# A change to a kernel

A Trainium2 kernel in raw Bass for eight cores. Each change is traced through the code before it is run; then its result is given, and at the end why.

## The inputs

From the reference program:

~~~python
kernel_name = 'mk_xattn_seq_d2_seqx_r4_d8e294'
~~~

The reference program's inputs, by name, type and shape, before any split over the cores:

~~~text
x: float32 [8, 256, 512]
ctx_2048: float32 [8, 256, 512]
L0_xattn_Wq: float32 [32, 256]
L0_xattn_bq: float32 [32]
L0_xattn_Wk: float32 [32, 256]
L0_xattn_bk: float32 [32]
L0_xattn_Wv: float32 [256, 256]
L0_xattn_bv: float32 [256]
L1_xattn_ln1_w: float32 [512]
L1_xattn_ln1_b: float32 [512]
L1_xattn_ln2_w: float32 [512]
L1_xattn_ln2_b: float32 [512]
L1_xattn_maa_x: float32 [512]
L1_xattn_maa_w1: float32 [512, 160]
L1_xattn_maa_w2: float32 [5, 32, 512]
L1_xattn_maa_stack: float32 [1, 5, 512]
L1_xattn_time_decay: float32 [512]
L1_xattn_td_w1: float32 [512, 64]
L1_xattn_td_w2: float32 [64, 512]
L1_xattn_u: float32 [32, 16, 1]
L1_xattn_Wr: float32 [512, 512]
L1_xattn_Wk: float32 [512, 512]
L1_xattn_Wv: float32 [512, 512]
L1_xattn_Wg: float32 [512, 512]
L1_xattn_Wo: float32 [512, 512]
L1_xattn_gn_w: float32 [512]
L1_xattn_gn_b: float32 [512]
L1_xattn_ffn_maa_k: float32 [512]
L1_xattn_ffn_maa_r: float32 [512]
L1_xattn_Wfk: float32 [512, 512]
L1_xattn_Wfr: float32 [512, 512]
L1_xattn_Wfv: float32 [512, 512]
~~~

## The kernel

This version passes the check below. Parts that the changes do not touch are left out, as marked.

~~~python
from contextlib import ExitStack
import concourse.bass as bass
from concourse import mybir
ALU = mybir.AluOpType
ACT = mybir.ActivationFunctionType
AX_X = mybir.AxisListType.X
F32 = mybir.dt.float32
NCORES = 8
P = 128
TOK, E = 256, 512
NH = 2
T = TOK // NH
NT = E // P
DQ = 32
H, D = 32, 16
SL = E // P
G = D // SL
DM, DD = 32, 64
NMIX = 5
MIX_K, MIX_W, MIX_V, MIX_R, MIX_G = range(NMIX)
ROW = TOK + 1
HROW = T + 1
HT = T // 2
T1 = HT + 1
DVE_KV = 2
SROWS = 4
PAIR = 2
GP = 2
CROWS = GP * SL
NCH = SL * G // GP
NS = 6
EPS = 1e-5
LAST_COLS = 160
FILL = 128
VECS = ["ln1_w", "ln1_b", "maa_x", "time_decay", "u", "gn_w", "gn_b", "ln2_w", "ln2_b", "ffn_k", "ffn_r"]
IDENT0 = 0
BV0 = IDENT0 + P
VEC0 = BV0 + NH
MAA0 = VEC0 + len(VECS) * SL
CONST_W = MAA0 + NMIX * SL
HEADS_W = H + 2 * P
STATE_W = SL * D + 2 * SL
FRONT_BANKS = {(0, "xnT"): 0, (0, "w1"): 1, (0, "m2"): 2, (0, "m1"): 6, (0, "m0"): 0, (0, "m3"): 5, (0, "v0"): 1, (0, "v1"): 3, (0, "v2"): 4, (0, "v3"): 7,
               (0, "td1"): 2, (0, "spread0"): 1, (0, "td2"): 2, (0, "k0"): 6, (0, "spread1"): 3, (1, "xnT"): 0, (0, "spread2"): 4, (0, "spread3"): 6,
               (0, "k"): 1, (0, "w1b"): 6, (1, "w1"): 0, (0, "m4"): 6, (1, "m2"): 2, (1, "m0"): 0, (0, "r"): 7, (1, "v"): 4,
               (1, "m1"): 2, (1, "m3"): 0, (1, "k"): 3, (1, "td1"): 2, (1, "td2"): 0, (0, "g"): 6, (1, "r"): 2, (1, "m4"): 0, (1, "g"): 0, (0, "fk"): 0}
FRONT = list(FRONT_BANKS)
AT = {use: i for i, use in enumerate(FRONT)}
FILLS = {"load": 8, "shift": 4, "h": 2, "mix": 7}
_INS = ["wqk", "bqk", "ctx", "x", "wv", "consts", "heads", "state", "maa_w1", "maa_w2", "td_w1", "td_w2",
        "Wv", "Wk", "Wr", "Wg", "Wo", "Wfk", "Wfr", "Wfv"]
def xattn_rwkv_kernel(nc, io, out_dram):
    with ExitStack() as ctx:
        def sb(name, *shape):
            return ctx.enter_context(nc.sbuf_tensor(name, list(shape), F32))
        def sem(name):
            return ctx.enter_context(nc.semaphore(name))
        states = sb("states", P, NS, CROWS, T)
        pairs = sb("pairs", P, NCH, CROWS, T1)
        wqk = states[:, 0:1, :, :].rearrange("p b r t -> p (b r t)")[:, 0:NH * 2 * P].rearrange("p (c d) -> p c d", d=2 * P)
        bqk = sb("bqk", P, 2)
        wv = sb("wv", P, NH, TOK)
        consts = sb("consts", P, CONST_W)
        heads = sb("heads", P, HEADS_W)
        state_in = sb("state_in", P, STATE_W)
        maa_w1 = sb("maa_w1", P, SL, NMIX * DM)
# ... lines 67 to 75 left out
        maa_stack = consts[:, MAA0:MAA0 + NMIX * SL].rearrange("p (f s) -> p f s", s=SL)
# ... lines 77 to 79 left out
        eps_col = sb("eps_col", P, 1)
        half_neg = sb("half_neg", P, 1)
# ... lines 82 to 92 left out
        ln_stat, ln_mv, ln_var, ln_rstd = sb("ln_stat", P, NH, 6), sb("ln_mv", P, NH, 2), sb("ln_var", P, NH), sb("ln_rstd", P, NH)
        xa, sx = sb("xa", P, SL, ROW), sb("sx", P, SL, TOK)
# ... lines 95 to 121 left out
        bank = [ctx.enter_context(nc.psum_tensor(f"bank{i}", [P, 512], F32)) for i in range(8)]
# ... lines 123 to 128 left out
        FV_COLS = (slice(0, E - LAST_COLS), slice(E - LAST_COLS, E))
        q_bank, k_bank, out_bank, value_bank = bank[0], bank[1], (bank[4], bank[5]), (bank[6], bank[7])
        score_bank, attnT_bank = bank[2:6], bank[0:4]
        def slots(ps):
            return ps[:, :].rearrange("p (s t) -> p s t", t=T)
        def toks(h):
            return slice(h * T, (h + 1) * T)
        def halves(x):
            return x.rearrange("p s (m e) -> p s m e", e=2)
        def firsts(x):
            return halves(x)[:, :, :, 0]
        def seconds(x):
            return halves(x)[:, :, :, 1]
        w_qk, ctx_landed, w_bqk, w_v0, w_const, w_heads, w_state, w_mix = (sem(n) for n in [
            "w_qk", "ctx_landed", "w_bqk", "w_v0", "w_const", "w_heads", "w_state", "w_mix"])
        x_landed = [sem(f"x{c}_landed") for c in range(NH)]
        w_landed = {n: sem(f"{n}_landed") for n in ["Wv", "Wk", "Wr", "Wg", "Wo", "Wfk", "Wfr", "Wfv"]}
        spread_ready = sem("spread_ready")
        vrep_landed = [sem(f"vrep{gp}_landed") for gp in range(G // GP)]
        out_stored = sem("out_stored")
        consts_set = sem("consts_set")
        q_filled, k_filled, q_ready, k_ready_a, v0_filled, vT_ready = sem("q_filled"), sem("k_filled"), sem("q_ready"), sem("k_ready_a"), sem("v0_filled"), sem("vT_ready")
        scores_filled, max_ready, exp_ready, sum_inv_ready = sem("scores_filled"), sem("max_ready"), sem("exp_ready"), sem("sum_inv_ready")
        attn_ready, attnT_filled = sem("attn_ready"), sem("attnT_filled")
        attnT_ready = [sem(f"attnT{n}_ready") for n in range(NT)]
        attn_filled, x_mid_ready = sem("attn_filled"), sem("x_mid_ready")
        front_filled = sem("front_filled")
        stat_ready, mv_ready, lvar_ready, lrstd_ready, xn_ready = (sem(n) for n in ["stat_ready", "mv_ready", "lvar_ready", "lrstd_ready", "xn_ready"])
        xa_prev_ready = sem("xa_prev_ready")
        xa_ready, sx_ready, sx1_ready, sx1_scaled, xx1_ready = (sem(n) for n in ["xa_ready", "sx_ready", "sx1_ready", "sx1_scaled", "xx1_ready"])
        xx_ready, ha_ready, hb_ready = sem("xx_ready"), sem("ha_ready"), [sem(f"hb{h}_ready") for h in range(NH)]
        mixed = [sem(f"mixed{f}") for f in range(NMIX)]
        xm_ready = [sem(f"xm{f}_ready") for f in range(NMIX)]
        slot_mixed, xv_ready = sem("slot_mixed"), sem("xv_ready")
        tw_ready, rate_ready, decay_ready, first_decay_ready = sem("tw_ready"), sem("rate_ready"), sem("decay_ready"), sem("first_decay_ready")
        w_ready, pair_decay_ready, pair_decay0_ready = sem("w_ready"), sem("pair_decay_ready"), sem("pair_decay0_ready")
        k_ready, v_ready, k_second_ready = sem("k_ready"), sem("v_ready"), sem("k_second_ready")
        k_first0_ready, k_first_ready = sem("k_first0_ready"), sem("k_first_ready")
        gate_ready, gate_w_ready = sem("gate_ready"), sem("gate_w_ready")
        pool_kv_ready, added, pool_added = sem("pool_kv_ready"), sem("added"), sem("pool_added")
# ... lines 169 to 187 left out
        DRAINED = {"xnT": (xa_ready, SL), "w1": (ha_ready, 1), "w1b": (hb_ready[0], 1), "k0": (k_second_ready, 1), "r": (prod_ready, NCH),
# ... lines 189 to 191 left out
        KEYS_READY = (2, 3)
        def drained(h, use):
            if use == "k":
                return k_second_ready, KEYS_READY[h]
            if use == "v":
                return v_ready, SL + 1
            if h == 0 and use in ("v0", "v1", "v2", "v3"):
                return v_ready, int(use[1]) + 1
            if use == "m2":
                return (xm_ready[MIX_V], 1) if h > 0 else (slot_mixed, SL)
            if use == "w1" and h > 0:
                return hb_ready[1], 1
            s, per = DRAINED[use]
            return s, (h + 1) * per
        def front_bank(h, use):
            return bank[FRONT_BANKS[h, use]]
        def filled(h, use):
            return AT[h, use] + 1
        def buf(h, c):
            return (h * NCH + c) % NS
        def products_of(h, c):
            return states[:, c, :, :] if h * NCH + c < DVE_KV else products_now
        def decay_rows(n):
            return decay_bank[n % 2][:, 0:SROWS * T1].rearrange("p (a t) -> p a t", t=T1)
        def kv_operands(h, c):
            s, gp = divmod(c, G // GP)
            v_rows = vrep[:, gp * GP:(gp + 1) * GP, :, toks(h)].rearrange("p g s t -> p (g s) t")
            k_row = k_mod[:, s, toks(h)].unsqueeze(1).to_broadcast([P, CROWS, T])
            return products_of(h, c)[:, :, :], v_rows, k_row
        def add_operands(h, c):
            two = halves(products_of(h, c)[:, :, :])
            return pairs[:, c, :, 1:T1], two[:, :, :, 0], two[:, :, :, 1]
        block = ctx.enter_context(nc.Block())
        @block.sync
        def _(sp):
            def load(dst, src, s):
                sp.dma_start(dst, src).then_inc(s, 16)
            load(wqk, io["wqk"], w_qk)
            load(ctx_in[:], io["ctx"].rearrange("(c p) n -> p c n", p=P), ctx_landed)
            for c in range(NH):
                load(x_in[:, c, :], io["x"][c * P:(c + 1) * P, :], x_landed[c])
            load(bqk[:], io["bqk"], w_bqk)
            load(wv[:], io["wv"], w_v0)
            load(consts[:], io["consts"], w_const)
            load(state_in[:], io["state"], w_state)
            load(maa_w1[:], io["maa_w1"], w_mix)
            load(maa_w2a[:], io["maa_w2"][0:P, :, :], w_mix)
            load(maa_w2b, io["maa_w2"][P:P + DM, :, :], w_mix)
            load(td_w1[:], io["td_w1"], w_mix)
            load(td_w2, io["td_w2"], w_mix)
            for n in ["Wv", "Wk", "Wr"]:
                load(w_proj[n][:], io[n], w_landed[n])
            load(heads[:], io["heads"], w_heads)
            load(w_proj["Wg"][:], io["Wg"], w_landed["Wg"])
            load(w_tok["Wo"][:], io["Wo"], w_landed["Wo"])
            load(w_proj["Wfk"][:], io["Wfk"], w_landed["Wfk"])
            for n in ["Wfr", "Wfv"]:
                load(w_tok[n][:], io[n], w_landed[n])
            sp.wait_ge(v_ready, SL + 1)
            for g in range(G):
                for to in range(G):
                    sp.dma_start(vrep[H * to:H * (to + 1), g, :, toks(1)], v_sb[H * g:H * (g + 1), :, toks(1)]).then_inc(vrep_landed[g // GP], 16)
            for h in range(NH):
                for c, cols in enumerate(FV_COLS):
                    sp.wait_ge(out_ready, h * len(FV_COLS) + c + 1)
                    sp.dma_start(out_dram[toks(h), cols], x_res[:, h, cols]).then_inc(out_stored, 16)
            sp.wait_ge(out_stored, 16 * NH * len(FV_COLS))
        W_MIX = 16 * 5
        CONSTS_SET = 4
        @block.tensor
        def _(pe):
            mm = nc.tensor.matmul
            def fill(n, idle=fill_bank):
                for _ in range(n):
                    mm(idle[:, 0:FILL], ones[:, 0:P], ones[:, :], start=True, stop=True)
            def attention_values(m):
                pe.wait_ge(w_v0, 16)
                for c in range(NH):
                    last = mm(value_bank[m // 2][:, (m % 2) * TOK:(m % 2 + 1) * TOK], ctx_in[:, c, m * P:(m + 1) * P], wv[:, c, :], start=(c == 0), stop=(c == NH - 1))
                last.then_inc(v0_filled, 1)
            def attention_scores():
                pe.wait_ge(w_qk, 16)
                pe.wait_ge(ctx_landed, 16)
                for c in range(NH):
                    last = mm(k_bank[:, :], wqk[:, c, P:2 * P], ctx_in[:, c, :], start=(c == 0), stop=(c == NH - 1))
                last.then_inc(k_filled, 1)
                for c in range(NH):
                    pe.wait_ge(x_landed[c], 16)
                    last = mm(q_bank[:, :], wqk[:, c, 0:P], x_in[:, c, :], start=(c == 0), stop=(c == NH - 1))
                last.then_inc(q_filled, 1)
                attention_values(0)
                pe.wait_ge(q_ready, 1)
                pe.wait_ge(k_ready_a, 1)
                for n in range(NT):
                    rows = slice(n * DQ, (n + 1) * DQ)
                    mm(score_bank[n][:, :], q_rep[rows, n * P:(n + 1) * P], k_rep[rows, :], start=True, stop=True).then_inc(scores_filled, 1)
                for m in range(1, NT):
                    attention_values(m)
# ... lines 290 to 306 left out
            def attention_out_wide(h):
                for m in range(NT):
                    last = mm(out_bank[h][:, :], vT[:, m, toks(h)], exp_T[:, :, m * P:(m + 1) * P], start=(m == 0), stop=(m == NT - 1))
                last.then_inc(attn_filled, 1)
            def claim(h, use):
                ps = FRONT_BANKS[h, use]
                before = [u for u in FRONT[:AT[h, use]] if FRONT_BANKS[u] == ps]
                if before:
                    pe.wait_ge(*drained(*before[-1]))
                return bank[ps]
            def front_xnT(h):
                pe.wait_ge(xn_ready, h + 1)
                ps = slots(claim(h, "xnT"))
                for s in range(SL):
                    last = nc.tensor.transpose(ps[:, s, :], xn[:, h, s * P:(s + 1) * P], ident)
                last.then_inc(front_filled, 1)
            def front_w1_first():
                pe.wait_ge(w_mix, W_MIX)
                ps = claim(0, "w1")
                for s in range(SL):
                    pe.wait_ge(xx_ready, s + 1)
                    last = mm(ps[:, 0:T], maa_w1[:, s, 0:P], xx[:, s, :], start=(s == 0), stop=(s == SL - 1))
                last.then_inc(front_filled, 1)
            def front_w1_gate():
                ps = claim(0, "w1b")
                for s in range(SL):
                    last = mm(ps[DD:DD + DM, 0:T], maa_w1[:, s, P:NMIX * DM], xx[:, s, :], start=(s == 0), stop=(s == SL - 1))
                last.then_inc(front_filled, 1)
            def front_w1(h):
# ... lines 336 to 340 left out
                for s in range(SL):
                    last = mm(ps[DD:DD + DM, T:2 * T], maa_w1[:, s, P:NMIX * DM], xx1[:, s, :], start=(s == 0), stop=(s == SL - 1))
                last.then_inc(front_filled, 1)
            def mix(h, *group):
                if MIX_G in group:
                    pe.wait_ge(hb_ready[h], 1)
                else:
                    pe.wait_ge(ha_ready, h + 1)
                if h > 0:
                    pe.wait_ge(hb_ready[1], 1)
                ps = [slots(claim(h, f"m{f}")) for f in group]
                for s in range(SL):
                    for f, of in zip(group, ps):
                        lo = f * DM % P
                        w2, hid = (maa_w2a, h_a) if f * DM < P else (maa_w2b, h_b)
                        last = mm(of[:, s, :], w2[lo:lo + DM, s, :], hid[lo:lo + DM, toks(h)], start=True, stop=True)
                        if s == SL - 1:
                            last.then_inc(front_filled, 1)
            def first_values():
                pe.wait_ge(w_landed["Wv"], 16)
                for s in range(SL):
                    pe.wait_ge(xv_ready, s + 1)
                    for o in range(SL):
                        ps = claim(0, f"v{o}") if s == 0 else front_bank(0, f"v{o}")
                        last = mm(ps[:, 0:T], w_proj["Wv"][:, s, o, :], xm[MIX_V][:, s, :], start=(s == 0), stop=(s == SL - 1))
                        if s == SL - 1:
                            last.then_inc(front_filled, 1)
            def project(h, use, name, f, outs=range(SL), last_part=True):
                pe.wait_ge(w_landed[name], 16)
                pe.wait_ge(xm_ready[f], h + 1 if f != MIX_V else 1)
                ps = slots(claim(h, use))
                for o in outs:
                    for s in range(SL):
                        last = mm(ps[:, o, :], w_proj[name][:, s, o, :], xm[f][:, s, :], start=(s == 0), stop=(s == SL - 1))
                if last_part:
                    last.then_inc(front_filled, 1)
            def spread(g):
                pe.wait_ge(v_ready, SL)
                ps = claim(0, f"spread{g}")
                for to in range(G):
                    last = mm(ps[H * to:H * (to + 1), :], ident[:, H * g:H * (g + 1)], v_sb[:, :, toks(0)], start=True, stop=True)
                last.then_inc(front_filled, 1)
            def td_hidden(h):
                pe.wait_ge(xm_ready[MIX_W], h + 1)
                ps = claim(h, "td1")
                for s in range(SL):
                    last = mm(ps[0:DD, 0:T], td_w1[:, s, :], xm[MIX_W][:, s, :], start=(s == 0), stop=(s == SL - 1))
                last.then_inc(front_filled, 1)
            def td_out(h):
                pe.wait_ge(tw_ready, h + 1)
                ps = slots(claim(h, "td2"))
                for s in range(SL):
                    last = mm(ps[:, s, :], td_w2[:, s, :], tw[:, toks(h)], start=True, stop=True)
                last.then_inc(front_filled, 1)
            def wkv_bonus(h):
                pe.wait_ge(w_heads, 16)
                pe.wait_ge(v_ready, SL + 1)
                pe.wait_ge(bonus_cross_ready, h + 1)
                for s in range(SL):
                    last = mm(head_bank[:, 0:T + HT], head_sum, bonus[:, s, :], start=(s == 0), stop=(s == SL - 1))
                last.then_inc(bonus_filled, 1)
# ... lines 402 to 414 left out
            def wkv_bonus_out(h):
                pe.wait_ge(bonus_v_ready, 2 * (h + 1))
                mm(reduce_bank[:, :], ident, bonus_v[:, :, toks(h)], start=False, stop=False)
                mm(seconds(slots(reduce_bank)), ident, bonus_v2[:, :, :], start=False, stop=False)
# ... lines 419 to 423 left out
            def token_sum(ps, x, w, slots_of, first, last, cols=slice(0, E)):
                for s in slots_of:
                    done = mm(ps[:, cols], x[:, s], w[:, s, cols], start=(first and s == slots_of[0]), stop=(last and s == slots_of[-1]))
                return done
# ... lines 428 to 433 left out
            def back_bias(h, slots_of, cols=slice(0, E)):
                pe.wait_ge(w_landed["Wo"], 16)
                pe.wait_ge(gate_b_ready, (h + 1) * SL)
                token_sum(wo_bank, gate_b[:, :, toks(h)], w_tok["Wo"], slots_of, False, False, cols)
# ... lines 438 to 479 left out
            def back_fv(h, c, slots_of=range(SL)):
# ... lines 481 to 485 left out
                else:
                    pe.wait_ge(scanned, NH * NCH * GP)
                cols = FV_COLS[c]
                for s in slots_of:
# ... lines 490 to 501 left out
            attention_out_wide(1)
            front_xnT(0)
            fill(FILLS["shift"])
            front_w1_first()
            fill(FILLS["h"])
            mix(0, MIX_V, MIX_W, MIX_K, MIX_R)
            fill(FILLS["mix"])
            first_values()
            td_hidden(0)
            spread(0)
            td_out(0)
            project(0, "k0", "Wk", MIX_K, range(0, 1))
            spread(1)
            front_xnT(1)
            spread(2)
            spread(3)
            project(0, "k", "Wk", MIX_K, range(1, SL))
            front_w1_gate()
            front_w1(1)
            mix(0, MIX_G)
# ... lines 522 to 569 left out
        def _(dve):
            v = nc.vector
            def attention():
                dve.wait_ge(w_bqk, 16)
                dve.wait_ge(q_filled, 1)
                v.tensor_scalar(q_rep, q_bank[:, :], bqk[:, 0:1], None, ALU.add).then_inc(q_ready, 1)
                row_max(0)
                row_max(1)
                invert(0)
                row_max(2)
                invert(1)
                row_max(3)
                invert(2)
                attn_copy(0)
                invert(3)
                attn_copy(1)
                attn_copy(3)
            def row_max(n):
                dve.wait_ge(scores_filled, n + 1)
                v.tensor_reduce(neg_max[:, n:n + 1], score_bank[n][:, :], AX_X, ALU.max, negate=True).then_inc(max_ready, 1)
            def invert(n):
                dve.wait_ge(exp_ready, n + 1)
                v.reciprocal(sum_inv[:, n:n + 1], row_sum[:, n:n + 1]).then_inc(sum_inv_ready, 1)
            def attn_copy(n):
                dve.wait_ge(attnT_filled, n + 1)
                v.tensor_copy(exp_T[:, n, :], attnT_bank[n][:, :]).then_inc(attnT_ready[n], 1)
            def attention_residual(h):
                dve.wait_ge(w_const, 16)
                dve.wait_ge(attn_filled, h + 1)
                v.scalar_tensor_tensor(x_res[:, h, :], out_bank[h][:, :], bv[:, h:h + 1], x_in[:, h, :], ALU.add, ALU.add).then_inc(x_mid_ready, 1)
            def normalise(dst, h, mean, inv_std, done):
                v.tensor_scalar(dst[:, h, :].rearrange("p (s g h) -> p h g s", s=SL, g=G), x_res[:, h, :].rearrange("p (h g s) -> p h g s", s=SL, g=G),
                                mean, inv_std, ALU.subtract, ALU.mult).then_inc(done, 1)
            def front_ln(h):
                dve.wait_ge(x_mid_ready, h + 1)
                v.bn_stats(ln_stat[:, h, :], x_res[:, h, :]).then_inc(stat_ready, 1)
                dve.wait_ge(stat_ready, h + 1)
                v.bn_aggr(ln_mv[:, h, :], ln_stat[:, h, :]).then_inc(mv_ready, 1)
                dve.wait_ge(mv_ready, h + 1)
                v.tensor_scalar(ln_var[:, h:h + 1], ln_mv[:, h, 1:2], EPS, None, ALU.add).then_inc(lvar_ready, 1)
            def front_ln_apply(h):
                dve.wait_ge(lrstd_ready, h + 1)
                normalise(xn, h, ln_mv[:, h, 0:1], ln_rstd[:, h:h + 1], xn_ready)
            def front_tokens(h):
                dve.wait_ge(w_const, 16)
                dve.wait_ge(xa_prev_ready, 1)
                for s in range(SL):
                    now = xa[:, s, h * T + 1:(h + 1) * T + 1]
                    dve.wait_ge(xa_ready, s + 1)
                    v.tensor_tensor(sx[:, s, toks(h)], xa[:, s, h * T:(h + 1) * T], now, ALU.subtract).then_inc(sx_ready, 1)
                    dve.wait_ge(sx_ready, s + 1)
                    v.scalar_tensor_tensor(xx[:, s, :], sx[:, s, toks(h)], vecs["maa_x"][:, s:s + 1], now, ALU.mult, ALU.add).then_inc(xx_ready, 1)
            def mix(h, f):
                if h > 0:
                    dve.wait_ge(sx1_ready, 1)
                ps = slots(front_bank(h, f"m{f}"))
                dve.wait_ge(front_filled, filled(h, f"m{f}"))
                for s in range(SL):
                    v.scalar_tensor_tensor(ps[:, s, :], ps[:, s, :], maa_stack[:, f, s:s + 1], sx[:, s, toks(h)], ALU.add, ALU.mult).then_inc(mixed[f], 1)
                done = h + 1 if f != MIX_V else 1
                dve.wait_ge(mixed[f], done * SL)
                if (h, f) == (1, MIX_G):
                    dve.wait_ge(front_filled, filled(0, "g"))
                v.tensor_tensor(xm[f][:, :, :], ps, xa[:, :, h * T + 1:(h + 1) * T + 1], ALU.add).then_inc(xm_ready[f], 1)
            def mix_values():
                dve.wait_ge(front_filled, filled(0, "m2"))
                x, ps = xm[MIX_V], slots(front_bank(0, "m2"))
                for s in range(SL):
                    v.scalar_tensor_tensor(x[:, s, :], ps[:, s, :], maa_stack[:, MIX_V, s:s + 1], sx[:, s, toks(0)], ALU.add, ALU.mult).then_inc(slot_mixed, 1)
                    dve.wait_ge(slot_mixed, s + 1)
                    v.tensor_tensor(x[:, s, :], x[:, s, :], xa[:, s, 1:T + 1], ALU.add).then_inc(xv_ready, 1)
            def first_decay():
                dve.wait_ge(w_ready, 1)
                v.tensor_tensor(pair_decay[:, 0, 0, 1:T1], firsts(w_tok1[:, 0:1, toks(0)])[:, 0, :], seconds(w_tok1[:, 0:1, toks(0)])[:, 0, :], ALU.mult).then_inc(pair_decay0_ready, 1)
                dve.wait_ge(xm_ready[MIX_R], 1)
                dve.wait_ge(pair_decay0_ready, 1)
                v.tensor_copy(decay_rows(0), pair_decay[:, 0, 0, :].unsqueeze(1).to_broadcast([P, SROWS, T1])).then_inc(first_decay_ready, 1)
            def first_key():
                dve.wait_ge(w_ready, 1)
                dve.wait_ge(k_ready, 1)
                some = slice(0, 1)
                v.tensor_tensor(firsts(k_mod[:, some, toks(0)]), firsts(k_sb[:, some, toks(0)]), seconds(w_tok1[:, some, toks(0)]), ALU.mult).then_inc(k_first0_ready, 1)
            def decay_of_pairs(h):
                some = slice(1, SL) if h == 0 else slice(0, SL)
                dve.wait_ge(w_ready, 2 + h)
                v.tensor_tensor(pair_decay[:, h, some, 1:T1], firsts(w_tok1[:, some, toks(h)]), seconds(w_tok1[:, some, toks(h)]), ALU.mult).then_inc(pair_decay_ready, 1)
            def wkv_bonus(h):
                dve.wait_ge(k_ready, KEYS_READY[h])
                dve.wait_ge(front_filled, filled(h, "r"))
                if h > 0:
                    dve.wait_ge(bonus_filled, h)
                ps = slots(front_bank(h, "r"))
                dve.wait_ge(uk_ready, (h + 1) * SL)
                v.tensor_tensor(bonus[:, :, 0:T], ps, bonus[:, :, 0:T], ALU.mult).then_inc(bonus_ready, SL)
                v.tensor_tensor(bonus[:, :, T:T + HT], seconds(ps), firsts(k_sb[:, :, toks(h)]), ALU.mult).then_inc(bonus_cross_ready, 1)
# ... lines 665 to 684 left out
            def wkv_add(h, c):
                dve.wait_ge(kv_ready, c + 1)
                v.tensor_tensor(*add_operands(h, c), ALU.add).then_inc(added, 1)
# ... lines 688 to 752 left out
            def back_ln_apply(h):
                dve.wait_ge(lrstd2_ready, h + 1)
                dve.wait_ge(x1_ready, h + 1)
                normalise(xn2, h, ln2_mv[:, h, 0:1], ln2_rstd[:, h:h + 1], xn2_ready)
# ... lines 757 to 763 left out
            def back_first_keys():
# ... lines 765 to 767 left out
                for s in range(SL):
                    v.scalar_tensor_tensor(xk2[:, s, 1:T], slots(shift_bank)[:, s, 1:T], ffn_vecs[:, 0, s:s + 1], xc[:, s, 2:T + 1], ALU.mult, ALU.add).then_inc(xk2_ready, 1)
            def back_receptance(h):
                now = xc[:, :, h * T + 1:(h + 1) * T + 1]
                dve.wait_ge(sx2_ready, SL)
                for s in range(SL):
                    v.scalar_tensor_tensor(xr2[:, s, toks(h)], sx2[:, s, toks(h)], vecs["ffn_r"][:, s:s + 1], now[:, s, :], ALU.mult, ALU.add).then_inc(xr2_ready, 1)
            def back_out(h):
                dve.wait_ge(th_ffn_ready, h + 1)
                for c, cols in enumerate(FV_COLS):
                    n = h * len(FV_COLS) + c + 1
                    dve.wait_ge(fv_filled, n)
                    v.scalar_tensor_tensor(th_ffn[:, h, cols], th_ffn[:, h, cols], 1.0, fv_bank[c][:, 0:cols.stop - cols.start], ALU.add, ALU.mult).then_inc(gated_ffn, 1)
                    dve.wait_ge(gated_ffn, n)
                    v.scalar_tensor_tensor(x_res[:, h, cols], th_ffn[:, h, cols], 0.5, x_res[:, h, cols], ALU.mult, ALU.add).then_inc(out_ready, 1)
            v.memset(ones[:, :], 1.0).then_inc(consts_set, 1)
            v.memset(eps_col[:, :], EPS).then_inc(consts_set, 1)
            v.memset(half_neg[:, :], -0.5).then_inc(consts_set, 1)
            v.memset(pair_decay[:, :, :, 0:1], 0.0).then_inc(consts_set, 1)
            dve.wait_ge(consts_set, CONSTS_SET)
            attention()
            attention_residual(0)
            front_ln(0)
            front_ln_apply(0)
            attention_residual(1)
            front_tokens(0)
            front_ln(1)
# ... lines 795 to 859 left out
        def _(act):
            a = nc.scalar.activation
            def attention_inputs():
                act.wait_ge(consts_set, CONSTS_SET)
                a(wait_col[:, :], half_neg[:, :], ACT.Exp)
                act.wait_ge(w_bqk, 16)
                act.wait_ge(k_filled, 1)
                a(k_rep, k_bank[:, :], ACT.Identity, bias=bqk[:, 1:2]).then_inc(k_ready_a, 1)
            def attention_exp(n):
                act.wait_ge(max_ready, n + 1)
                a(exp_n[:, n, :], score_bank[n][:, :], ACT.Exp, bias=neg_max[:, n:n + 1], accum_out=row_sum[:, n:n + 1]).then_inc(exp_ready, 1)
            def value_copy(c):
                act.wait_ge(v0_filled, 2 * c + 2)
                a(vT[:, 2 * c:2 * c + 2, :].rearrange("p m c -> p (m c)"), value_bank[c][:, :], ACT.Copy).then_inc(vT_ready, 1)
            def attn_copy(n):
                act.wait_ge(attnT_filled, n + 1)
                a(exp_T[:, n, :], attnT_bank[n][:, :], ACT.Copy).then_inc(attnT_ready[n], 1)
            def front_prev():
                act.wait_ge(w_state, 16)
                a(xa[:, :, 0], prev_att, ACT.Copy).then_inc(xa_prev_ready, 1)
            def front_xa(h):
                act.wait_ge(front_filled, filled(h, "xnT"))
                ps = slots(front_bank(h, "xnT"))
                for s in range(SL):
                    a(xa[:, s, h * T + 1:(h + 1) * T + 1], ps[:, s, :], ACT.Identity, bias=vecs["ln1_b"][:, s:s + 1], scale=vecs["ln1_w"][:, s:s + 1]).then_inc(xa_ready, 1)
            def front_h(h):
                act.wait_ge(front_filled, filled(h, "w1"))
                ps = front_bank(h, "w1")
                a(h_a[:, toks(h)], ps[:, 0:T], ACT.Tanh).then_inc(ha_ready, 1)
                if h > 0:
                    a(h_b[:, toks(h)], ps[DD:DD + DM, T:2 * T], ACT.Tanh).then_inc(hb_ready[1], 1)
            def front_h_gate():
                act.wait_ge(front_filled, filled(0, "w1b"))
                a(h_b[:, toks(0)], front_bank(0, "w1b")[DD:DD + DM, 0:T], ACT.Tanh).then_inc(hb_ready[0], 1)
            def td_hidden(h):
                act.wait_ge(front_filled, filled(h, "td1"))
                a(tw[:, toks(h)], front_bank(h, "td1")[0:DD, 0:T], ACT.Tanh).then_inc(tw_ready, 1)
            def td_rate(h, s):
                act.wait_ge(front_filled, filled(h, "td2"))
                if h > 0:
                    act.wait_ge(w_ready, 2)
                a(rate[:, s, :], slots(front_bank(h, "td2"))[:, s, :], ACT.Exp, bias=vecs["time_decay"][:, s:s + 1]).then_inc(rate_ready, 1)
            def td_token(h, some):
                act.wait_ge(rate_ready, h * SL + some.stop)
                a(w_tok1[:, some, toks(h)], rate[:, some, :], ACT.Exp, scale=-1.0).then_inc(w_ready, 1)
            def td_decay(h, s):
# ... lines 906 to 909 left out
                if n >= 2:
                    act.wait_ge(scanned, (n - 1) * (G // GP) * GP)
                a(decay_rows(n), pair_decay[:, h, s, :].unsqueeze(1).to_broadcast([P, SROWS, T1]), ACT.Copy).then_inc(decay_ready, 1)
            def shift_scale():
                act.wait_ge(sx1_ready, 1)
                for s in range(SL):
                    a(xx1[:, s, :], sx[:, s, toks(1)], ACT.Copy, scale=vecs["maa_x"][:, s:s + 1]).then_inc(sx1_scaled, 1)
            def evacuate(h, use, dst, ready):
                act.wait_ge(front_filled, filled(h, use))
                a(dst[:, :, toks(h)], slots(front_bank(h, use)), ACT.Copy).then_inc(ready, 1)
            def spread(g):
                act.wait_ge(front_filled, filled(0, f"spread{g}"))
                a(vrep[:, g, :, toks(0)], slots(front_bank(0, f"spread{g}")), ACT.Copy).then_inc(spread_ready, 1)
            def first_values():
                for o in range(SL):
                    act.wait_ge(front_filled, filled(0, f"v{o}"))
                    a(v_sb[:, o, toks(0)], front_bank(0, f"v{o}")[:, 0:T], ACT.Copy).then_inc(v_ready, 1)
# ... lines 927 to 931 left out
            def front_gate(h):
                act.wait_ge(front_filled, filled(h, "g"))
                a(gate[:, :, toks(h)], slots(front_bank(h, "g")), ACT.Silu).then_inc(gate_ready, 1)
# ... lines 935 to 942 left out
            def wkv_finish(h):
                act.wait_ge(reduced, (h + 1) * SL)
                for q in range(0, SL, PAIR):
                    a(y[:, q:q + PAIR, toks(h)], slots(reduce_bank)[:, q:q + PAIR, :], ACT.Copy).then_inc(y_ready, PAIR)
            def back_x1(h):
                act.wait_ge(stat2_ready, h + 1)
                a(x_res[:, h, :], wo_bank[:, :], ACT.Copy).then_inc(x1_ready, 1)
# ... lines 950 to 954 left out
            def bring_sqrt():
                a(wait_col[:, :], eps_col[:, :], ACT.Sqrt)
            def back_gstd(h):
                act.wait_ge(var_filled, h + 1)
                a(rstd[:, toks(h)], var_of, ACT.Sqrt, bias=eps_col[:, 0:1]).then_inc(gstd_ready, 1)
# ... lines 960 to 974 left out
            def back_scale_shift():
                act.wait_ge(xk2_ready, SL)
                for s in range(SL):
                    a(xr2[:, s, 1:T], slots(shift_bank)[:, s, 1:T], ACT.Copy, scale=ffn_vecs[:, 1, s:s + 1]).then_inc(xr2_scaled, 1)
# ... lines 979 to 997 left out
            def back_th(h):
                act.wait_ge(fr_filled, h + 1)
                act.wait_ge(weighted, NH)
                a(th_ffn[:, h, :], fr_bank[h][:, :], ACT.Tanh, scale=0.5).then_inc(th_ffn_ready, 1)
            attention_inputs()
            attention_exp(0)
            attention_exp(1)
            value_copy(0)
            attention_exp(2)
            attention_exp(3)
            value_copy(1)
            attn_copy(2)
            front_prev()
            front_xa(0)
            front_h(0)
            first_values()
            td_hidden(0)
            spread(0)
            td_rate(0, 0)
            td_token(0, slice(0, 1))
# ... lines 1018 to 1066 left out
        @block.gpsimd
        def _(pool):
            g_ = nc.gpsimd
            def ln_power(h, var, rstd_col, lvar_s, lrstd_s):
                pool.wait_ge(lvar_s, h + 1)
                g_.tensor_tensor(rstd_col[:, h:h + 1], var[:, h:h + 1], half_neg[:, 0:1], ALU.pow).then_inc(lrstd_s, 1)
            def row0_first():
                g_.tensor_copy(pairs[:, :, :, 0], state0.rearrange("p (c r) -> p c r", r=CROWS)).then_inc(row0_ready, 1)
            def row0(c):
                pool.wait_ge(prod_ready, c + 2)
                g_.tensor_copy(pairs[:, c:c + 2, :, 0], pairs[:, c:c + 2, :, HT]).then_inc(row0_ready, 1)
            def keys(h):
                some = slice(1, SL) if h == 0 else slice(0, SL)
                pool.wait_ge(k_ready, KEYS_READY[h])
                pool.wait_ge(w_ready, 2 + h)
                g_.tensor_tensor(firsts(k_mod[:, some, toks(h)]), firsts(k_sb[:, some, toks(h)]), seconds(w_tok1[:, some, toks(h)]), ALU.mult).then_inc(k_first_ready, 1)
            def products(h, c):
                s, gp = divmod(c, G // GP)
                if h == 0 and s == 0:
                    pool.wait_ge(k_first0_ready, 1)
                    pool.wait_ge(k_second_ready, 1)
                else:
                    pool.wait_ge(k_first_ready, h + 1)
                    pool.wait_ge(k_second_ready, KEYS_READY[h])
                if h == 0:
                    pool.wait_ge(spread_ready, GP * (gp + 1))
                else:
                    pool.wait_ge(vrep_landed[gp], 16 * GP * G)
# ... lines 1095 to 1103 left out
            def ffn_scales():
                for i, n in enumerate(["ffn_k", "ffn_r"]):
                    g_.tensor_tensor(ffn_vecs[:, i, :], vecs[n], vecs["ln2_w"], ALU.mult).then_inc(ffn_vecs_ready, 1)
            def first_token():
                pool.wait_ge(xc_ready, 1 + SL)
                g_.tensor_tensor(ffn_first[:, 0, :], xc[:, :, 0], xc[:, :, 1], ALU.subtract).then_inc(sx2_first_ready, 1)
                pool.wait_ge(sx2_first_ready, 1)
                for i, n in enumerate(["ffn_k", "ffn_r"]):
                    g_.tensor_tensor(ffn_first[:, 1 + i, :], ffn_first[:, 0, :], vecs[n], ALU.mult).then_inc(first_scaled, 1)
                pool.wait_ge(first_scaled, 2)
                for i, x in enumerate([xk2, xr2]):
                    g_.tensor_tensor(x[:, :, 0], ffn_first[:, 1 + i, :], xc[:, :, 1], ALU.add).then_inc(first_added, 1)
            def receptance_add():
                pool.wait_ge(xr2_scaled, SL)
                g_.tensor_tensor(xr2[:, :, 1:T], xr2[:, :, 1:T], xc[:, :, 2:T + 1], ALU.add).then_inc(xr2_ready, SL)
            def front_shift():
                pool.wait_ge(xa_ready, NH * SL)
                g_.tensor_tensor(sx[:, :, toks(1)], xa[:, :, T:2 * T], xa[:, :, T + 1:2 * T + 1], ALU.subtract).then_inc(sx1_ready, 1)
            def front_input():
                pool.wait_ge(sx1_scaled, SL)
                g_.tensor_tensor(xx1[:, :, :], xx1[:, :, :], xa[:, :, T + 1:2 * T + 1], ALU.add).then_inc(xx1_ready, 1)
            pool.wait_ge(consts_set, CONSTS_SET)
            for n in range(NT):
                pool.wait_ge(sum_inv_ready, n + 1)
                g_.tensor_scalar(exp_n[:, n, :], exp_n[:, n, :], sum_inv[:, n:n + 1], 1.0, ALU.mult, ALU.mult).then_inc(attn_ready, 1)
            for h in range(NH):
                ln_power(h, ln_var, ln_rstd, lvar_ready, lrstd_ready)
            pool.wait_ge(w_const, 16)
            pool.wait_ge(v0_filled, NT)
            g_.tensor_tensor(shift_diff[:, 1:T], ident[:, 0:T - 1], ident[:, 1:T], ALU.subtract).then_inc(shift_diff_ready, 1)
            pool.wait_ge(w_state, 16)
            row0_first()
            ffn_scales()
# ... lines 1137 to 1157 left out
def kernel(**inputs):
# ... lines 1159 to 1162 left out
    def t(name):
        return np.asarray(inputs[name])
    def channels(w, axis):
        shape = w.shape
        w = w.reshape(shape[:axis] + (H, G, SL) + shape[axis + 1:]).swapaxes(axis, axis + 1)
        return w.reshape(shape[:axis] + (P, SL) + shape[axis + 1:])
    def by_partition(w):
        return w.reshape(w.shape[0] // P, P, -1).swapaxes(0, 1)
    def proj(name):
        return channels(channels(t(name).T, 1), 0).swapaxes(2, 3)
    pre0, pre1 = "L0_xattn_", "L1_xattn_"
    part = np.arange(P)
    same_head = (part[:, None] % H == part[None, :] % H).astype(np.float32)
    column = {n: channels(t(pre1 + {"ffn_k": "ffn_maa_k", "ffn_r": "ffn_maa_r"}.get(n, n)).reshape(E), 0) for n in VECS}
    stack = channels(t(pre1 + "maa_stack").reshape(NMIX, E), 1).transpose(1, 0, 2).reshape(P, NMIX * SL)
    arrays = {
        "wqk": np.concatenate([by_partition(t(pre0 + "Wq").T)] * (P // DQ) + [by_partition(t(pre0 + "Wk").T)] * (P // DQ), axis=2),
        "bqk": np.concatenate([np.stack([t(pre0 + "bq"), t(pre0 + "bk")], axis=1)] * (P // DQ), axis=0),
        "wv": by_partition(t(pre0 + "Wv").T),
        "consts": np.concatenate([np.eye(P, dtype=np.float32), by_partition(t(pre0 + "bv").reshape(TOK, 1))[:, :, 0]] + [column[n] for n in VECS] + [stack], axis=1),
        "heads": np.concatenate([same_head[:, 0:H], same_head, same_head * np.float32(1.0 / D)], axis=1),
        "maa_w1": channels(t(pre1 + "maa_w1"), 0),
        "maa_w2": channels(t(pre1 + "maa_w2").reshape(NMIX * DM, E), 1).transpose(0, 2, 1),
# ... lines 1186 to 1195 left out
    for core in range(NCORES):
        c = context[core]
        states = c[2:2 + D].reshape(H, G, SL * D).swapaxes(0, 1).reshape(P, SL * D)
# ... lines 1199 to 1201 left out
    io = {n: nc.dram_tensor(f"in_{n}", given[0][f"in_{n}"].shape, _mybir.dt.from_np(given[0][f"in_{n}"].dtype), kind="ExternalInput").ap() for n in _INS}
    out = nc.dram_tensor("out", (TOK, E), _mybir.dt.float32, kind="ExternalOutput").ap()
# ... lines 1204 to 1207 left out
~~~

## The check

Each version is built for the chip and then run in the instruction-level simulator with its race detector on. The run must end, and the outputs must be finite and agree with the reference within bounds. A version can fail by a data race, a semaphore race, a deadlock, NaN or inf, wrong values, a read of memory that it has not written, or a refusal by the build. The simulator fills memory that was never written with NaN and refuses most reads of bytes that still belong to an earlier tile.

## Change 1, to the kernel above

~~~diff
--- before.py
+++ after.py
@@ -41,12 +41,12 @@
 HEADS_W = H + 2 * P
 STATE_W = SL * D + 2 * SL
 FRONT_BANKS = {(0, "xnT"): 0, (0, "w1"): 1, (0, "m2"): 2, (0, "m1"): 6, (0, "m0"): 0, (0, "m3"): 5, (0, "v0"): 1, (0, "v1"): 3, (0, "v2"): 4, (0, "v3"): 7,
-               (0, "td1"): 2, (0, "spread0"): 1, (0, "td2"): 2, (0, "k0"): 6, (0, "spread1"): 3, (1, "xnT"): 0, (0, "spread2"): 4, (0, "spread3"): 6,
+               (0, "td1"): 2, (0, "spread0"): 1, (0, "td2"): 2, (0, "k0"): 6, (0, "spread1"): 3, (0, "td2s"): 2, (1, "xnT"): 0, (0, "spread2"): 4, (0, "spread3"): 6,
                (0, "k"): 1, (0, "w1b"): 6, (1, "w1"): 0, (0, "m4"): 6, (1, "m2"): 2, (1, "m0"): 0, (0, "r"): 7, (1, "v"): 4,
                (1, "m1"): 2, (1, "m3"): 0, (1, "k"): 3, (1, "td1"): 2, (1, "td2"): 0, (0, "g"): 6, (1, "r"): 2, (1, "m4"): 0, (1, "g"): 0, (0, "fk"): 0}
 FRONT = list(FRONT_BANKS)
 AT = {use: i for i, use in enumerate(FRONT)}
-FILLS = {"load": 8, "shift": 4, "h": 2, "mix": 7}
+FILLS = {"load": 12, "shift": 4, "h": 2}
 _INS = ["wqk", "bqk", "ctx", "x", "wv", "consts", "heads", "state", "maa_w1", "maa_w2", "td_w1", "td_w2",
         "Wv", "Wk", "Wr", "Wg", "Wo", "Wfk", "Wfr", "Wfv"]
 def xattn_rwkv_kernel(nc, io, out_dram):
@@ -57,6 +57,7 @@
             return ctx.enter_context(nc.semaphore(name))
         states = sb("states", P, NS, CROWS, T)
         pairs = sb("pairs", P, NCH, CROWS, T1)
+        wqk_in = states[:, 1:2, :, :].rearrange("p b r t -> p (b r t)")[:, 0:2 * NH * DQ].rearrange("p (n d) -> p n d", d=DQ)
         wqk = states[:, 0:1, :, :].rearrange("p b r t -> p (b r t)")[:, 0:NH * 2 * P].rearrange("p (c d) -> p c d", d=2 * P)
         bqk = sb("bqk", P, 2)
         wv = sb("wv", P, NH, TOK)
@@ -147,6 +148,7 @@
         vrep_landed = [sem(f"vrep{gp}_landed") for gp in range(G // GP)]
         out_stored = sem("out_stored")
         consts_set = sem("consts_set")
+        wqk_ready = sem("wqk_ready")
         q_filled, k_filled, q_ready, k_ready_a, v0_filled, vT_ready = sem("q_filled"), sem("k_filled"), sem("q_ready"), sem("k_ready_a"), sem("v0_filled"), sem("vT_ready")
         scores_filled, max_ready, exp_ready, sum_inv_ready = sem("scores_filled"), sem("max_ready"), sem("exp_ready"), sem("sum_inv_ready")
         attn_ready, attnT_filled = sem("attn_ready"), sem("attnT_filled")
@@ -154,12 +156,13 @@
         attn_filled, x_mid_ready = sem("attn_filled"), sem("x_mid_ready")
         front_filled = sem("front_filled")
         stat_ready, mv_ready, lvar_ready, lrstd_ready, xn_ready = (sem(n) for n in ["stat_ready", "mv_ready", "lvar_ready", "lrstd_ready", "xn_ready"])
+        first_std_ready = sem("first_std_ready")
         xa_prev_ready = sem("xa_prev_ready")
         xa_ready, sx_ready, sx1_ready, sx1_scaled, xx1_ready = (sem(n) for n in ["xa_ready", "sx_ready", "sx1_ready", "sx1_scaled", "xx1_ready"])
         xx_ready, ha_ready, hb_ready = sem("xx_ready"), sem("ha_ready"), [sem(f"hb{h}_ready") for h in range(NH)]
         mixed = [sem(f"mixed{f}") for f in range(NMIX)]
         xm_ready = [sem(f"xm{f}_ready") for f in range(NMIX)]
-        slot_mixed, xv_ready = sem("slot_mixed"), sem("xv_ready")
+        slot_filled, slot_mixed, xv_ready = sem("slot_filled"), sem("slot_mixed"), sem("xv_ready")
         tw_ready, rate_ready, decay_ready, first_decay_ready = sem("tw_ready"), sem("rate_ready"), sem("decay_ready"), sem("first_decay_ready")
         w_ready, pair_decay_ready, pair_decay0_ready = sem("w_ready"), sem("pair_decay_ready"), sem("pair_decay0_ready")
         k_ready, v_ready, k_second_ready = sem("k_ready"), sem("v_ready"), sem("k_second_ready")
@@ -199,6 +202,10 @@
                 return v_ready, int(use[1]) + 1
             if use == "m2":
                 return (xm_ready[MIX_V], 1) if h > 0 else (slot_mixed, SL)
+            if use == "td2" and h == 0:
+                return rate_ready, 1
+            if use == "td2s":
+                return rate_ready, SL
             if use == "w1" and h > 0:
                 return hb_ready[1], 1
             s, per = DRAINED[use]
@@ -226,7 +233,7 @@
         def _(sp):
             def load(dst, src, s):
                 sp.dma_start(dst, src).then_inc(s, 16)
-            load(wqk, io["wqk"], w_qk)
+            load(wqk_in.rearrange("p (c n) d -> p c (n d)", n=2), io["wqk"], w_qk)
             load(ctx_in[:], io["ctx"].rearrange("(c p) n -> p c n", p=P), ctx_landed)
             for c in range(NH):
                 load(x_in[:, c, :], io["x"][c * P:(c + 1) * P, :], x_landed[c])
@@ -270,7 +277,7 @@
                     last = mm(value_bank[m // 2][:, (m % 2) * TOK:(m % 2 + 1) * TOK], ctx_in[:, c, m * P:(m + 1) * P], wv[:, c, :], start=(c == 0), stop=(c == NH - 1))
                 last.then_inc(v0_filled, 1)
             def attention_scores():
-                pe.wait_ge(w_qk, 16)
+                pe.wait_ge(wqk_ready, 1)
                 pe.wait_ge(ctx_landed, 16)
                 for c in range(NH):
                     last = mm(k_bank[:, :], wqk[:, c, P:2 * P], ctx_in[:, c, :], start=(c == 0), stop=(c == NH - 1))
@@ -356,6 +363,8 @@
                         last = mm(of[:, s, :], w2[lo:lo + DM, s, :], hid[lo:lo + DM, toks(h)], start=True, stop=True)
                         if s == SL - 1:
                             last.then_inc(front_filled, 1)
+                        elif (h, f) == (0, MIX_V):
+                            last.then_inc(slot_filled, 1)
             def first_values():
                 pe.wait_ge(w_landed["Wv"], 16)
                 for s in range(SL):
@@ -386,10 +395,10 @@
                 for s in range(SL):
                     last = mm(ps[0:DD, 0:T], td_w1[:, s, :], xm[MIX_W][:, s, :], start=(s == 0), stop=(s == SL - 1))
                 last.then_inc(front_filled, 1)
-            def td_out(h):
+            def td_out(h, use="td2", slots_of=range(SL)):
                 pe.wait_ge(tw_ready, h + 1)
-                ps = slots(claim(h, "td2"))
-                for s in range(SL):
+                ps = slots(claim(h, use))
+                for s in slots_of:
                     last = mm(ps[:, s, :], td_w2[:, s, :], tw[:, toks(h)], start=True, stop=True)
                 last.then_inc(front_filled, 1)
             def wkv_bonus(h):
@@ -505,13 +514,13 @@
             front_w1_first()
             fill(FILLS["h"])
             mix(0, MIX_V, MIX_W, MIX_K, MIX_R)
-            fill(FILLS["mix"])
             first_values()
             td_hidden(0)
             spread(0)
-            td_out(0)
+            td_out(0, "td2", range(0, 1))
             project(0, "k0", "Wk", MIX_K, range(0, 1))
             spread(1)
+            td_out(0, "td2s", range(1, SL))
             front_xnT(1)
             spread(2)
             spread(3)
@@ -584,6 +593,9 @@
                 invert(3)
                 attn_copy(1)
                 attn_copy(3)
+            def weights_four_times():
+                dve.wait_ge(w_qk, 16)
+                v.tensor_copy(wqk.rearrange("p c (n a d) -> p (c n) a d", n=2, d=DQ), wqk_in.unsqueeze(2).to_broadcast([P, 2 * NH, P // DQ, DQ])).then_inc(wqk_ready, 1)
             def row_max(n):
                 dve.wait_ge(scores_filled, n + 1)
                 v.tensor_reduce(neg_max[:, n:n + 1], score_bank[n][:, :], AX_X, ALU.max, negate=True).then_inc(max_ready, 1)
@@ -605,9 +617,14 @@
                 v.bn_stats(ln_stat[:, h, :], x_res[:, h, :]).then_inc(stat_ready, 1)
                 dve.wait_ge(stat_ready, h + 1)
                 v.bn_aggr(ln_mv[:, h, :], ln_stat[:, h, :]).then_inc(mv_ready, 1)
+                if h == 0:
+                    return
                 dve.wait_ge(mv_ready, h + 1)
                 v.tensor_scalar(ln_var[:, h:h + 1], ln_mv[:, h, 1:2], EPS, None, ALU.add).then_inc(lvar_ready, 1)
             def front_ln_apply(h):
+                if h == 0:
+                    dve.wait_ge(first_std_ready, 1)
+                    v.reciprocal(ln_rstd[:, 0:1], ln_var[:, 0:1]).then_inc(lrstd_ready, 1)
                 dve.wait_ge(lrstd_ready, h + 1)
                 normalise(xn, h, ln_mv[:, h, 0:1], ln_rstd[:, h:h + 1], xn_ready)
             def front_tokens(h):
@@ -632,9 +649,12 @@
                     dve.wait_ge(front_filled, filled(0, "g"))
                 v.tensor_tensor(xm[f][:, :, :], ps, xa[:, :, h * T + 1:(h + 1) * T + 1], ALU.add).then_inc(xm_ready[f], 1)
             def mix_values():
-                dve.wait_ge(front_filled, filled(0, "m2"))
                 x, ps = xm[MIX_V], slots(front_bank(0, "m2"))
                 for s in range(SL):
+                    if s < SL - 1:
+                        dve.wait_ge(slot_filled, s + 1)
+                    else:
+                        dve.wait_ge(front_filled, filled(0, "m2"))
                     v.scalar_tensor_tensor(x[:, s, :], ps[:, s, :], maa_stack[:, MIX_V, s:s + 1], sx[:, s, toks(0)], ALU.add, ALU.mult).then_inc(slot_mixed, 1)
                     dve.wait_ge(slot_mixed, s + 1)
                     v.tensor_tensor(x[:, s, :], x[:, s, :], xa[:, s, 1:T + 1], ALU.add).then_inc(xv_ready, 1)
@@ -785,6 +805,7 @@
             v.memset(half_neg[:, :], -0.5).then_inc(consts_set, 1)
             v.memset(pair_decay[:, :, :, 0:1], 0.0).then_inc(consts_set, 1)
             dve.wait_ge(consts_set, CONSTS_SET)
+            weights_four_times()
             attention()
             attention_residual(0)
             front_ln(0)
@@ -877,6 +898,9 @@
             def front_prev():
                 act.wait_ge(w_state, 16)
                 a(xa[:, :, 0], prev_att, ACT.Copy).then_inc(xa_prev_ready, 1)
+            def first_std():
+                act.wait_ge(mv_ready, 1)
+                a(ln_var[:, 0:1], ln_mv[:, 0, 1:2], ACT.Sqrt, bias=eps_col[:, 0:1]).then_inc(first_std_ready, 1)
             def front_xa(h):
                 act.wait_ge(front_filled, filled(h, "xnT"))
                 ps = slots(front_bank(h, "xnT"))
@@ -895,7 +919,7 @@
                 act.wait_ge(front_filled, filled(h, "td1"))
                 a(tw[:, toks(h)], front_bank(h, "td1")[0:DD, 0:T], ACT.Tanh).then_inc(tw_ready, 1)
             def td_rate(h, s):
-                act.wait_ge(front_filled, filled(h, "td2"))
+                act.wait_ge(front_filled, filled(h, "td2s" if h == 0 and s > 0 else "td2"))
                 if h > 0:
                     act.wait_ge(w_ready, 2)
                 a(rate[:, s, :], slots(front_bank(h, "td2"))[:, s, :], ACT.Exp, bias=vecs["time_decay"][:, s:s + 1]).then_inc(rate_ready, 1)
@@ -1008,6 +1032,8 @@
             value_copy(1)
             attn_copy(2)
             front_prev()
+            bring_sqrt()
+            first_std()
             front_xa(0)
             front_h(0)
             first_values()
@@ -1070,6 +1096,9 @@
             def ln_power(h, var, rstd_col, lvar_s, lrstd_s):
                 pool.wait_ge(lvar_s, h + 1)
                 g_.tensor_tensor(rstd_col[:, h:h + 1], var[:, h:h + 1], half_neg[:, 0:1], ALU.pow).then_inc(lrstd_s, 1)
+            def first_power():
+                pool.wait_ge(lvar_ready, 1)
+                g_.tensor_tensor(ln_rstd[:, 1:2], ln_var[:, 1:2], half_neg[:, 0:1], ALU.pow).then_inc(lrstd_ready, 1)
             def row0_first():
                 g_.tensor_copy(pairs[:, :, :, 0], state0.rearrange("p (c r) -> p c r", r=CROWS)).then_inc(row0_ready, 1)
             def row0(c):
@@ -1126,8 +1155,7 @@
             for n in range(NT):
                 pool.wait_ge(sum_inv_ready, n + 1)
                 g_.tensor_scalar(exp_n[:, n, :], exp_n[:, n, :], sum_inv[:, n:n + 1], 1.0, ALU.mult, ALU.mult).then_inc(attn_ready, 1)
-            for h in range(NH):
-                ln_power(h, ln_var, ln_rstd, lvar_ready, lrstd_ready)
+            first_power()
             pool.wait_ge(w_const, 16)
             pool.wait_ge(v0_filled, NT)
             g_.tensor_tensor(shift_diff[:, 1:T], ident[:, 0:T - 1], ident[:, 1:T], ALU.subtract).then_inc(shift_diff_ready, 1)
@@ -1176,7 +1204,7 @@
     column = {n: channels(t(pre1 + {"ffn_k": "ffn_maa_k", "ffn_r": "ffn_maa_r"}.get(n, n)).reshape(E), 0) for n in VECS}
     stack = channels(t(pre1 + "maa_stack").reshape(NMIX, E), 1).transpose(1, 0, 2).reshape(P, NMIX * SL)
     arrays = {
-        "wqk": np.concatenate([by_partition(t(pre0 + "Wq").T)] * (P // DQ) + [by_partition(t(pre0 + "Wk").T)] * (P // DQ), axis=2),
+        "wqk": np.concatenate([by_partition(t(pre0 + "Wq").T), by_partition(t(pre0 + "Wk").T)], axis=2),
         "bqk": np.concatenate([np.stack([t(pre0 + "bq"), t(pre0 + "bk")], axis=1)] * (P // DQ), axis=0),
         "wv": by_partition(t(pre0 + "Wv").T),
         "consts": np.concatenate([np.eye(P, dtype=np.float32), by_partition(t(pre0 + "bv").reshape(TOK, 1))[:, :, 0]] + [column[n] for n in VECS] + [stack], axis=1),
~~~

### Trace

1. Hunks in order.
- `FRONT_BANKS` gains `(0, "td2s"): 2` after `spread1`. `FILLS` loses "mix", and "load" goes from 8 to 12.
- `wqk_in` is a view of 128 columns in `states` slot 1.
- New semaphores are `wqk_ready`, `first_std_ready` and `slot_filled`.
- `drained` gives `td2` at h=0 `(rate_ready, 1)` and `td2s` `(rate_ready, SL)`.
- The wqk DMA lands in `wqk_in`, and PE waits for `wqk_ready`.
- PE `mix` increments `slot_filled` for m2 slots 0 to 2.
- `td_out` takes a use and slots. Its calls are split, and `fill(FILLS["mix"])` is gone.
- DVE gains `weights_four_times`, an early return in `front_ln(0)`, a reciprocal in `front_ln_apply(0)` and per-slot waits in `mix_values`.
- ACT gains `bring_sqrt()` and `first_std()`, and `td_rate` picks `td2s`.
- Pool replaces the `ln_power` loop with `first_power`.
- The host wqk array is narrower.

2. wqk shapes. On the host, `by_partition` of a [256, 32] matrix is [128, 2, 32], and two joined on axis 2 give [128, 2, 64]. The destination `"p (c n) d -> p c (n d)"` of [P, 4, 32] is [P, 2, 64], so they agree. The view needs 4*32 = 128 of the slot's 8*128 = 1024 columns. The copy's output is `wqk` with strides c 256, n 128, a 32, d 1, and (c n) merges since 256 = 2*128. Its input is `wqk_in` broadcast over a = 4. Columns 0:128 become Q four times and 128:256 K four times, as `wqk[:, c, P:2 * P]` expects. Both operands are fp32 in SBUF, legal for VectorE.

3. wqk ordering. The copy follows `dve.wait_ge(w_qk, 16)` and increments `wqk_ready`, on which PE waits before its first read. Could slot 1 be overwritten too early? The products for (0, 1) go to `states[:, 1]`, far behind scores and projections that depend on `wqk_ready`, so that write is ordered. Whether another view among the left-out lines 67 to 75 and 82 to 92 lies in slot 1 is not shown.

4. First LayerNorm. DVE `front_ln(0)` stops after `bn_aggr`, with `mv_ready` = 1. ACT waits for 1, writes sqrt(var + eps) into `ln_var[:, 0:1]` and increments `first_std_ready`. DVE waits for that, and the reciprocal takes `lrstd_ready` to 1. The wait of 1 then covers the same-engine read that the Trainium skill's VectorE page says needs a semaphore. The value is 1/sqrt(var + eps), as before. `eps_col` is covered by `act.wait_ge(consts_set, CONSTS_SET)`.

5. Can `lrstd_ready` be met by the wrong increment? Pool's `first_power` needs `lvar_ready` >= 1. That increment now comes only from `front_ln(1)`, which DVE issues after the wait for 1 in `front_ln_apply(0)`. For h=1, `mv_ready` 2 is waited for, Pool adds the second `lrstd_ready`, and the wait for 2 needs both. No semaphore race here. ACT reaches `first_std` after `attn_copy(2)` and `front_prev`. Neither needs the first `xn`, so no cycle forms.

6. td2 split. PE issues td2, k0, spread0's successor `spread1`, td2s, then xnT(1). The `FRONT` order is td2, k0, spread1, td2s, (1, xnT), so every `filled` count matches. `claim(0, "td2s")` finds td2 last in bank 2 and waits for `rate_ready` 1. ACT's `td_rate(0, 0)` needs only td2, so it can run. ACT's read of slot 0 is thereby finished before PE writes slots 1 to 3 of bank 2. `td_rate(0, 1..3)` waits for td2s. (1, m2) then claims bank 2 behind `rate_ready` 4. Each `start=True` matmul clears bits, but no slot accumulates. The split is in order both for data and for the bank.

7. Fills. Removing "mix" together with its call leaves no printed reader. Twelve fills in place of 8 at load time alter only PE time. Lines 490 to 501 are left out.

8. m2 by slot, counts. PE's loop runs s outside and f inside, over (V, W, K, R) in banks 2, 0, 6, 5.
- s=0: m2 slot 0 gives `slot_filled` 1, then m0, m1 and m3 slot 0 follow.
- s=1: m2 slot 1 gives 2.
- s=2: m2 slot 2 gives 3.
- s=3: m2 slot 3 increments `front_filled`, first of the group, matching `filled(0, "m2")`.

DVE waits for 1, 2, 3 and then `front_filled`. Each slot's bytes are written before their read.

9. Is bank 2 shared at the same time? After `dve.wait_ge(slot_filled, 1)`, DVE runs `v.scalar_tensor_tensor(x[:, s, :], ps[:, s, :], ...)`, reading 128 partitions by 128 columns of bank 2. PE meanwhile has no wait inside `for s in range(SL)`. After three matmuls in other banks it issues `mm(of[:, 1, :], ...)`, which writes bank 2 on all four quadrants. Nothing on PE waits for `slot_mixed` before `claim(0, "td1")`, long after slot 3. So the slot 0 read is unordered against the writes of slots 1, 2 and 3. The slot 1 read is unordered against the writes of 2 and 3, and the slot 2 read against the write of 3.

10. Do disjoint columns save it? The Trainium skill's PSUM page says a TensorE write and a VectorE read on one bank and quadrant collide even at disjoint columns, with no arbitration, and colliding reads return wrong data. Slots are 128 fp32 each, so all four fill one 2 KiB bank. The old `dve.wait_ge(front_filled, filled(0, "m2"))` at the head of `mix_values` kept the engines apart, since m2's last write came before it. That wait now stands only before s = 3.

11. Does timing separate them? PE has three small matmuls between m2 slots. DVE must see the semaphore, start and stream 128 elements at about one per cycle. The intervals can overlap, and no dependency forbids it. Elsewhere the kernel puts in a wait whose only purpose is the bank: `claim` waits for td2 before td2s. The m2 change has no such wait.

12. Weighing. The weight copy, the LayerNorm path, the td2 split and all counts close. The fault left is TensorE writing m2 slots 1 to 3 in bank 2 while VectorE reads an earlier slot of it. It is missing order on every schedule, and the actual overlap depends on timing. The forecast is a data race of the PSUM bank kind. The remaining doubt is whether the intervals meet in the simulator and what the unseen views hold.

Verdict before the run: it fails with a data race (chance of passing: 20 in 100).

### Result

The version failed with a data race.

~~~text
PsumBankConflict: PSUM bank conflict (core 0): DVE READ(bank2) and the earlier PE WRITE(bank2) both use PSUM bank 2, partitions 0-31, and nothing orders them: the earlier instruction is PE instruction #91 and engine DVE is only synchronized with PE instructions through #79.
Prior Instruction I-235 :  PE Matmult out=[dt.float32@bank2_set+384:[[512, 128], [1, 128]]] in=[dt.float32@h_a_set+16384:[[256, 32], [1, 128]], dt.float32@maa_w2a_set+33152:[[512, 32], [1, 128]]] start_tensor_calc=True stop_tensor_calc=True tile_size=(32, 128) tile_position=(64, 0)  update:S[front_filled]++1
Current Instruction I-831 : DVE TensorScalarPtr wait:S[slot_filled]>=1 out=[dt.float32@xm2_set:[[512, 128], [1, 128]]] in=[dt.float32@bank2_set:[[512, 128], [1, 128]], dt.float32@consts_set+182:[[194, 128], [1, 1]], dt.float32@sx_set:[[1024, 128], [1, 128]]] op0=AluOpType.add reverse0=False op1=AluOpType.mult reverse1=False apply_transpose=False is_tensor_scalar_addr=False is_scalar_tensor_tensor=True is_tensor_tensor_scan=False negate_second_output=False  update:S[slot_mixed]++1
~~~

## Trying a fix

Step 9 found this: I-831 is the slot 0 read behind `slot_filled` 1, PE #91 (I-235) m2's slot 3 write at bank2+384. A repair must make each later m2 write wait for the preceding read; `slot_mixed` already counts those reads, so slot handoff survives.

~~~diff
--- before.py
+++ after.py
@@ -359,4 +359,6 @@
                 for s in range(SL):
                     for f, of in zip(group, ps):
+                        if (h, f) == (0, MIX_V) and s > 0:
+                            pe.wait_ge(slot_mixed, s)
                         lo = f * DM % P
                         w2, hid = (maa_w2a, h_a) if f * DM < P else (maa_w2b, h_b)
~~~

PE writes slot s only after `slot_mixed` reaches s, and DVE reads it only after its fill, so the two alternate on bank 2. The new risk is a deadlock if DVE waits for another mix use first, but the message shows DVE synchronized only through #79, before #91, so no such wait precedes slot 0. Views in the left-out lines over `states` slot 1 remain a smaller doubt. Chance of passing: 88 in 100.

The patched version passed the check.

The pass confirms the order of TensorE and VectorE on bank 2 and shows no deadlock in the check; the patched version was not run on a chip. The patch cures the fault. The try says that a repair must make each later m2 write wait for the preceding read. That holds only if the slot handoff is kept: the old wait for m2's `front_filled` before the first read orders the engines too. With all four slots in one bank, the slot handoff requires this alternation. It gives up PE's free run through the mix group: each m2 write after slot 0, and the matmuls behind it, now wait for DVE. The slot handoff stays.

## Why change 1 failed

The rule comes from the Trainium skill's PSUM page and the message: a TensorE write and a VectorE read on one bank and quadrant must be ordered, even at disjoint columns. Before the change, the wait for m2's `front_filled` at the head of `mix_values` supplied that order. The change let DVE read slot 0 at `slot_filled` 1, while nothing held back PE's writes of m2 slots 1 to 3 in the same bank.

On a chip the same overlap raises `PSUM_COLLISION` and mostly gives wrong data to the reader, by the same page. Whether the two accesses meet in time there is not run.

The trace in hindsight. The forecast was right. Steps 9 and 10 decided it: no PE wait inside the slot loop, and disjoint columns giving no protection. Step 8 is wrong on one detail: `MIX_W` is 1 and `MIX_K` is 0, so after m2 PE writes m1 in bank 6 and then m0 in bank 0, and the banks run 2, 6, 0, 5. The slip does not touch the argument, since m2 still comes first and three matmuls in other banks still follow it. Step 11 doubted whether timing separates the accesses. The result settles this for the check, which objects to the missing order itself. Step 3 left other views in slot 1 of `states` open, and step 7 left lines 490 to 501 open. The patched version leaves the weight copy, the LayerNorm path and the td2 split as the change made them, and it passed the check.

To carry over. When a consumer is changed to wait per slot instead of for the whole PSUM tile, check whether the producer still writes other slots of the same bank after the first signal. Distinct columns do not separate any two of TensorE, VectorE and ScalarE; only another bank or quadrant, or an order between the two accesses such as a wait, does.
